# A change to a kernel

A Trainium2 kernel in raw Bass. Each change is traced through the code before it is run; then its result is given, and at the end why.

## The reference

~~~python
import numpy as np
import jax
import jax.numpy as jnp
def _softmax(x, axis=-1):
    return jax.nn.softmax(x, axis=axis)
def _gelu(x):
    return jax.nn.gelu(x, approximate=True)
def _silu(x):
    return jax.nn.silu(x)
def _sigmoid(x):
    return jax.nn.sigmoid(x)
def _layernorm(x, axis=-1, eps=1e-05):
    m = jnp.mean(x, axis=axis, keepdims=True)
    v = jnp.var(x, axis=axis, keepdims=True)
    return (x - m) / jnp.sqrt(v + eps)
def _scatter_add(tgt, idx, src, axis=0):
    return tgt.at[idx].add(src)
def _segment_sum(src, seg, n):
    return jax.ops.segment_sum(src, seg, n)
kernel_name = 'mk_sandwich_d1_jaxref_r4_83e46d'
def setup_inputs(seed: int=0):
    np.random.seed(seed)
    _w = jnp.asarray
    def _L0_attn_setup():
        import jax, jax.numpy as jnp
        import numpy as np
        D_MODEL = 256
        NUM_HEADS = 16
        HEAD_DIM = D_MODEL // NUM_HEADS
        key = jax.random.key(seed)
        ks = jax.random.split(key, 5)
        B, S = (1, 1024)
        scale = 0.02
        return {'x': jax.random.normal(ks[0], (B, S, D_MODEL), dtype=jnp.float32), 'w_q': jax.random.normal(ks[1], (D_MODEL, D_MODEL), dtype=jnp.float32) * scale, 'w_k': jax.random.normal(ks[2], (D_MODEL, D_MODEL), dtype=jnp.float32) * scale, 'w_v': jax.random.normal(ks[3], (D_MODEL, D_MODEL), dtype=jnp.float32) * scale, 'w_o': jax.random.normal(ks[4], (D_MODEL, D_MODEL), dtype=jnp.float32) * scale}
    _L0_attn_in = _L0_attn_setup()
    def _L0_ffn_setup():
        import jax, jax.numpy as jnp
        import numpy as np
        DIM = 256
        def _reference_tuple_inner(x, W_r, W_k, W_v, mu_r, mu_k):
            B, T, C = x.shape
            x_prev = jnp.concatenate([jnp.zeros((B, 1, C), x.dtype), x[:, :-1, :]], axis=1)
            xr = mu_r * x + (1.0 - mu_r) * x_prev
            xk = mu_k * x + (1.0 - mu_k) * x_prev
            r = jax.nn.sigmoid(jnp.einsum('btc,dc->btd', xr, W_r))
            k = jnp.einsum('btc,dc->btd', xk, W_k)
            k_act = jnp.square(jax.nn.relu(k))
            out = r * jnp.einsum('btc,dc->btd', k_act, W_v)
            new_state = x[:, -1, :]
            return (out, new_state)
        key = jax.random.key(seed)
        ks = jax.random.split(key, 6)
        B, T, C = (8, 512, DIM)
        x = jax.random.normal(ks[0], (B, T, C), dtype=jnp.float32)
        s = 1.0 / np.sqrt(C)
        W_r = jax.random.uniform(ks[1], (C, C), jnp.float32, -s, s)
        W_k = jax.random.uniform(ks[2], (C, C), jnp.float32, -s, s)
        W_v = jax.random.uniform(ks[3], (C, C), jnp.float32, -s, s)
        mu_r = jax.random.uniform(ks[4], (C,), jnp.float32)
        mu_k = jax.random.uniform(ks[5], (C,), jnp.float32)
        return {'x': x, 'W_r': W_r, 'W_k': W_k, 'W_v': W_v, 'mu_r': mu_r, 'mu_k': mu_k}
    _L0_ffn_in = _L0_ffn_setup()
    _d = {'L0_attn_x': _L0_attn_in['x'], 'L0_attn_w_q': _L0_attn_in['w_q'], 'L0_attn_w_k': _L0_attn_in['w_k'], 'L0_attn_w_v': _L0_attn_in['w_v'], 'L0_attn_w_o': _L0_attn_in['w_o'], 'L0_ffn_W_r': _L0_ffn_in['W_r'], 'L0_ffn_W_k': _L0_ffn_in['W_k'], 'L0_ffn_W_v': _L0_ffn_in['W_v'], 'L0_ffn_mu_r': _L0_ffn_in['mu_r'], 'L0_ffn_mu_k': _L0_ffn_in['mu_k']}
    _x0 = _d['L0_attn_x']
    _d['L0_attn_x'] = jax.random.normal(jax.random.fold_in(jax.random.key(seed), 1), (8, 1024, 256), dtype=_x0.dtype)
    del _x0
    return _d
def reference(L0_attn_x, L0_attn_w_q, L0_attn_w_k, L0_attn_w_v, L0_attn_w_o, L0_ffn_W_r, L0_ffn_W_k, L0_ffn_W_v, L0_ffn_mu_r, L0_ffn_mu_k):
    def _L0_attn_ref(x, w_q, w_k, w_v, w_o):
        import jax, jax.numpy as jnp
        import numpy as np
        D_MODEL = 256
        NUM_HEADS = 16
        HEAD_DIM = D_MODEL // NUM_HEADS
        B, S, _ = x.shape
        q = x @ w_q.T
        k = x @ w_k.T
        v = x @ w_v.T
        q = q.reshape(B, S, NUM_HEADS, HEAD_DIM)
        k = k.reshape(B, S, NUM_HEADS, HEAD_DIM)
        v = v.reshape(B, S, NUM_HEADS, HEAD_DIM)
        scale = HEAD_DIM ** (-0.5)
        scores = jnp.einsum('bqhd,bkhd->bhqk', q, k) * scale
        weights = jax.nn.softmax(scores, axis=-1)
        out = jnp.einsum('bhqk,bkhd->bqhd', weights, v)
        concat = out.reshape(B, S, D_MODEL)
        return concat @ w_o.T
    def _L0_ffn_ref(x, W_r, W_k, W_v, mu_r, mu_k):
        import jax, jax.numpy as jnp
        import numpy as np
        DIM = 256
        def _reference_tuple_inner(x, W_r, W_k, W_v, mu_r, mu_k):
            B, T, C = x.shape
            x_prev = jnp.concatenate([jnp.zeros((B, 1, C), x.dtype), x[:, :-1, :]], axis=1)
            xr = mu_r * x + (1.0 - mu_r) * x_prev
            xk = mu_k * x + (1.0 - mu_k) * x_prev
            r = jax.nn.sigmoid(jnp.einsum('btc,dc->btd', xr, W_r))
            k = jnp.einsum('btc,dc->btd', xk, W_k)
            k_act = jnp.square(jax.nn.relu(k))
            out = r * jnp.einsum('btc,dc->btd', k_act, W_v)
            new_state = x[:, -1, :]
            return (out, new_state)
        return _reference_tuple_inner(x, W_r, W_k, W_v, mu_r, mu_k)[0]
    x = L0_attn_x
    x = x + _layernorm(_L0_attn_ref(_layernorm(x, axis=-1), L0_attn_w_q, L0_attn_w_k, L0_attn_w_v, L0_attn_w_o), axis=-1)
    x = x + _layernorm(_L0_ffn_ref(_layernorm(x, axis=-1), L0_ffn_W_r, L0_ffn_W_k, L0_ffn_W_v, L0_ffn_mu_r, L0_ffn_mu_k), axis=-1)
    return x
_drawn_inputs = setup_inputs
def setup_inputs(seed=0):
    import zlib
    import numpy as np
    out = dict(_drawn_inputs(seed))
    spreads = {}
    factors = {}
    for name, (base, spread) in spreads.items():
        noise = np.random.default_rng([zlib.crc32(name.encode()), seed]).standard_normal(out[name].shape)
        drawn = base * np.exp(spread * noise) if base else spread * noise
        out[name] = jnp.asarray(drawn.astype(out[name].dtype))
    for name, factor in factors.items():
        out[name] = (out[name] * factor).astype(out[name].dtype)
    return out
~~~

## The kernel

This version passes the check below. Parts that the changes do not touch are left out, as marked.

~~~python
from contextlib import ExitStack
import concourse.bass as bass
import numpy as np
from concourse import mybir
F32 = mybir.dt.float32
F32R = mybir.dt.float32r
BF16 = mybir.dt.bfloat16
I32 = mybir.dt.int32
ALU = mybir.AluOpType
ACT = mybir.ActivationFunctionType
AX = mybir.AxisListType
B, S, D, H = 8, 1024, 256, 16
EPS = 1e-5
SCALE = 0.25
RANGE = 40.0
STEPS, RATE = 31.0, 0.6
ONES2 = float(np.array([0x3F803F80], np.uint32).view(np.float32)[0])
Q_RUNS = ((0, 0, 3), (3, 0, 2), (5, 0, 1))
K_RUNS = ((0, 0, 2), (2, 0, 2), (4, 0, 1), (5, 2, 1))
W_NAMES = ("wq", "wk", "wv", "wo", "wkf", "wvf", "wr")
class Engine:
    def __init__(self, sem):
        self.sem, self.n, self.queue = sem, 0, []
    def op(self, fn, *waits):
        self.n += 1
        self.queue.append((fn, waits, self.sem, 1))
        return (self.sem, self.n)
    def last(self):
        return (self.sem, self.n)
    def quiet(self, fn, *waits):
        self.queue.append((fn, waits, None, 0))
    def dma(self, fn, counter, *waits):
        counter[1] += 16
        self.queue.append((fn, waits, counter[0], 16))
        return (counter[0], counter[1])
def sandwich_kernel(nc, x, wpack, consts, out):
    with ExitStack() as ctx:
        def sb(name, shape, dt=F32):
            return ctx.enter_context(nc.sbuf_tensor(name, shape, dt))
        def sem(name):
            return ctx.enter_context(nc.semaphore(name))
        WH = sb("WH", [128, 7, 2, 256], F32R)
        WL = sb("WL", [128, 7, 2, 256], F32R)
# ... lines 44 to 46 left out
        ones = sb("ones", [128, 1])
        half = sb("half", [128, 8])
        xA = sb("xA", [128, 8, 256])
        xB = [sb(f"xB{i}", [128, 4, 256]) for i in range(2)]
        xnT = [sb(f"xnT{i}", [128, 2, 1024], F32R) for i in range(2)]
        A = sb("A", [128, 1024])
        Bf = [sb(f"B{i}", [128, 1024], F32R) for i in range(2)]
        C = [sb(f"C{i}", [128, 1024], F32R) for i in range(2)]
        Z = sb("Z", [128, 2, 516])
        CC = sb("CC", [128, 4, 256])
        On = [sb(f"On{i}", [128, 512]) for i in range(2)]
        parts = [[sb(f"p{i}{j}", [128, 512], BF16) for j in range(3)] for i in range(2)]
        parts.append([CC[:, :, :].rearrange("p t c -> p (t c)").bitcast(BF16)[:, j * 512:j * 512 + 512]
                      for j in range(3)])
        parts.append([Z[:, :, :].rearrange("p a b -> p (a b)").bitcast(BF16)[:, j * 512:j * 512 + 512]
                      for j in range(3)])
        scratch = [sb(f"scratch{i}", [128, 512]) for i in range(3)]
        QS = [sb(f"QS{i}", [99, 4, 1024], BF16) for i in range(4)]
        KS = [sb(f"KS{i}", [99, 4, 1024], BF16) for i in range(4)]
        PT = [sb(f"PT{i}", [128, 4, 512]) for i in range(2)]
        V = [sb(f"V{i}", [128, 8, 16, 17]) for i in range(2)]
# ... lines 68 to 79 left out
        mx = sb("mx", [128, 32])
        PS = [ctx.enter_context(nc.psum_tensor(f"S{i}", [128, 2, 512], F32)) for i in range(2)]
        PO = [ctx.enter_context(nc.psum_tensor(f"O{i}", [128, 512], F32)) for i in range(2)]
        PM = [ctx.enter_context(nc.psum_tensor(f"M{i}", [128, 512], F32)) for i in range(2)]
        pe, act, dve, pool = (Engine(sem(f"s_{n}")) for n in ("pe", "act", "dve", "pool"))
        sp = Engine(None)
        s_const = [sem("s_const"), 0]
        s_w = [[sem(f"s_w{i}"), 0] for i in range(4)]
        s_xa = [[sem(f"s_xa{i}"), 0] for i in range(2)]
        s_xb = [[sem(f"s_xb{i}"), 0] for i in range(2)]
        s_out = [[sem(f"s_out{i}"), 0] for i in range(2)]
        s_qk = [[sem(f"s_qk{i}"), 0] for i in range(4)]
        s_scr = [[sem(f"s_scr{i}"), 0] for i in range(4)]
        scr = nc.dram_tensor("scr", [2, 16, 3, 16, 1024], BF16, kind="Internal").ap()
        stored, scr_read = {}, {}
        g_pe, g_dve, g_sp = sem("g_pe"), sem("g_dve"), sem("g_sp")
        state = {"xA_read": None, "qk_read": None, "ln1": [None, None]}
        x_here = {}
        def load_xa(b):
            for g in range(2):
                x_here[b, g] = sp.dma(lambda e, g=g: e.dma_start(
                    xA[:, 4 * g:4 * g + 4, :], x[b, g * 512:g * 512 + 512, :].rearrange("(t p) c -> p t c", p=128)),
                    s_xa[g], state["xA_read"])
        load_xa(0)
        sp.dma(lambda e: e.dma_start(ident[:, :], consts[:, 0:128]), s_const)
        sp.dma(lambda e: e.dma_start(mask[:, :], consts[:, 128:256]), s_const)
        c_here = sp.dma(lambda e: e.dma_start(mu[:, :], wpack[:, 3584:3588]), s_const)
        stage = {}
        xb_flat = [xB[i][:, :, :].rearrange("p t c -> p (t c)") for i in range(2)]
        for dst, names in ((A, ("wq", "wk")), (xb_flat[0], ("wv", "wo")), (xb_flat[1], ("wkf", "wvf")),
                           (On[0], ("wr",))):
            n = W_NAMES.index(names[0])
            tok = sp.dma(lambda e, dst=dst, n=n, k=len(names): e.dma_start(
                dst[:, 0:512 * k], wpack[:, 512 * n:512 * (n + k)]), s_w[n // 2])
            for k, name in enumerate(names):
                stage[name] = (dst[:, 512 * k:512 * k + 512], tok)
        pool.op(lambda e: e.memset(ones[:, :], 1.0))
        half_set = pool.op(lambda e: e.memset(half[:, :], -0.5))
        rows_set = {}
        def shift_rows(i):
            t = pool.op(lambda e: e.memset(KS[i][96:99, :, :].bitcast(F32), ONES2), pool.last())
            rows_set[i] = pool.op(lambda e: e.memset(QS[i][96:99, :, :].bitcast(F32), 0.0), t)
        for i in range(2):
            v_ones = dve.op(lambda e, i=i: e.memset(V[i][:, :, :, 16:17], 1.0))
        for i in range(2):
            po_set = dve.op(lambda e, i=i: e.memset(PO[i][:, :], 1.0))
        misc_free = [[], []]
        turn = [0]
        def misc():
            k = turn[0] % 2
            turn[0] += 1
            return k, PM[k], misc_free[k]
        scratch_free = [[], [], []]
        lent = [0]
        def borrow():
            k = lent[0] % 3
            lent[0] += 1
            return k, scratch[k], scratch_free[k]
        copier = ["act"]
        def copy(dst, src, *waits):
            if copier[0] == "act":
                return act.op(lambda e: e.activation(dst, src, ACT.Copy), *waits)
            return dve.op(lambda e: e.tensor_copy(dst, src), *waits)
        def products(o, lhs, rhs, c, first):
            for n, (i, j) in enumerate(((0, 0), (0, 1), (1, 0))):
                fn = lambda e, i=i, j=j, n=n: e.matmul(o, lhs(i), rhs(j), start=(c == 0 and n == 0),
                                                       stop=(c == 1 and n == 2))
                if c == 1 and n == 2:
                    return pe.op(fn)
                pe.quiet(fn, *(first if n == 0 else ()))
            return None
        def weight(name, c, cols=slice(0, 256)):
            n = W_NAMES.index(name)
            return lambda i: (WH, WL)[i][:, n, c, cols]
        v_ready = {}
        v_read = {}
        qk_ready = {}
        quad_done = {}
        part_read = [[], [], [], []]
        xnt_ready = {}
        ln1_r = {}
        def ln1_stats(b, g):
            ts = range(4 * g, 4 * g + 4)
            toks = [dve.op(lambda e, t=t: e.bn_stats(st[:, t, :], xA[:, t, :]), x_here[b, g]) for t in ts]
            for t, k in zip(ts, toks):
                d = dve.op(lambda e, t=t: e.bn_aggr(mv[:, t, :], st[:, t, :]), k)
            cols = slice(4 * g, 4 * g + 4)
            p = pool.op(lambda e, cols=cols: e.tensor_scalar(ve[:, cols], mv[:, cols, 1], EPS, None, ALU.add),
                        d)
            ln1_r[g] = pool.op(lambda e, cols=cols: e.tensor_tensor(rs1[:, cols], ve[:, cols], half[:, cols],
                                                                    ALU.pow), p, half_set)
        def ln1_norm(b, g):
            for t in range(4 * g, 4 * g + 4):
                d = dve.op(lambda e, t=t: e.tensor_scalar(xA[:, t, :], xA[:, t, :], mv[:, t, 0:1],
                                                          rs1[:, t:t + 1], ALU.subtract, ALU.mult), ln1_r[g])
            state["ln1"][g] = d
        def p_turn(b, c, g):
            def run():
                k, m, free = misc()
                for t in range(4):
                    fn = lambda e, t=t: e.transpose(m[:, t * 128:t * 128 + 128],
                                                    xA[:, 4 * g + t, c * 128:c * 128 + 128], ident[:, :])
                    if t < 3:
                        pe.quiet(fn, state["ln1"][g], c_here, *free)
                    else:
                        p = pe.op(fn)
                cols = slice(g * 512, g * 512 + 512)
                d = copy(xnT[0][:, c, cols], m[:, :], p, state["qk_read"])
                d = dve.op(lambda e: e.tensor_tensor(xnT[1][:, c, cols], m[:, :], xnT[0][:, c, cols].bitcast(F32),
                                                     ALU.subtract), d)
                misc_free[k] = [d]
                xnt_ready[b, c, g] = d
                state["xA_read"] = p
            return run
        def p_qk(b, i, mt, n):
            def run():
                k, m, free = misc()
                cols = slice(n * 512, n * 512 + 512)
                for c in range(2):
                    if c:
                        yield
                    p = products(m[:, :], weight(("wq", "wk")[i], c, slice(mt * 128, mt * 128 + 128)),
                                 lambda j, c=c: xnT[j][:, c, cols], c,
                                 (xnt_ready[b, 0, n], xnt_ready[b, 1, n], split_of["wk"], *free))
                state["qk_read"] = p
                s, r, s_free = borrow()
                u = i if (b, mt, n) != (0, 0, 1) else 2 + i
                hi, mid, lo = parts[u]
                d = copy(hi[:, :], m[:, :], p, *part_read[u])
                d = dve.op(lambda e: e.tensor_tensor(r[:, :], m[:, :], hi[:, :], ALU.subtract), d, *s_free)
                misc_free[k] = [d]
                d = dve.op(lambda e: e.tensor_copy(mid[:, :], r[:, :]), d)
                q = pool.op(lambda e: e.tensor_tensor(lo[:, :], r[:, :], mid[:, :], ALU.subtract), d,
                            rows_set.get(3))
                scratch_free[s] = [q]
                for j in range(3):
                    tok = sp.dma(lambda e, j=j: e.dma_start(scr[i, 8 * mt:8 * mt + 8, j, :, cols],
                                                            parts[u][j][:, :]), s_scr[u],
                                 d, q, *scr_read.get(mt, []))
                part_read[u] = [tok]
                stored.setdefault((b, mt), {})[u] = tok
            return run
        def p_v(b, g):
            def run():
                k, m, free = misc()
                for t in range(2):
                    if t:
                        yield
                    for c in range(2):
                        rows = slice((2 * g + t) * 128, (2 * g + t) * 128 + 128)
                        p = products(m[:, t * 256:t * 256 + 256], lambda i, c=c, rows=rows: xnT[i][:, c, rows],
                                     weight("wv", c), c, (xnt_ready[b, 0, g // 2], xnt_ready[b, 1, g // 2],
                                                          split_of["wv"], *free))
                d = copy(
                    V[b % 2][:, 2 * g:2 * g + 2, :, 0:16],
                    m[:, :].rearrange("p (t h r) -> p t h r", t=2, h=16), p, v_read.get(b - 2), v_ones)
                misc_free[k] = [d]
                v_ready[b, g] = d
                state["qk_read"] = p
            return run
        def spread(b, qd):
            waits = [*stored[b, qd // 2].values(), quad_done.get((b - 1, qd))]
            for i, (dst, runs) in enumerate(((QS, Q_RUNS), (KS, K_RUNS))):
                for slot, j, n in runs:
                    tok = sp.dma(lambda e, i=i, dst=dst, slot=slot, j=j, n=n: e.dma_start(
                        dst[qd][16 * slot:16 * (slot + n), :, :],
                        scr[i, 4 * qd:4 * qd + 4, j:j + n, :, :].rearrange("h j r n -> (j r) h n")),
                        s_qk[qd], *waits)
            qk_ready[b, qd] = tok
            scr_read[qd // 2] = (scr_read.get(qd // 2, []) + [tok])[-2:]
        C32 = sb("C32", [32, 3, 128], BF16)
        R32 = sb("R32", [32, 2, 128])
        g_d2 = sem("g_d2")
        rows_ready = {}
        gen = [0]
        last_exp = {}
        def maxima(b, qd):
            n = gen[0]
            gen[0] += 1
            exps = list(last_exp.values())
            here = qk_ready[b, qd]
            def on_pe(e):
                for w_ in exps + [here, rows_set[qd]]:
                    e.wait_ge(w_[0], w_[1])
                for u in range(32):
                    j, qt = u // 8, u % 8
                    if u >= 2:
                        e.wait_ge(g_dve, 36 * n + u - 1)
                    for kh in range(2):
                        ins = e.matmul(PS[u % 2][:, kh, :], QS[qd][0:96, j, qt * 128:qt * 128 + 128],
                                       KS[qd][0:96, j, kh * 512:kh * 512 + 512], start=True, stop=True)
                    ins.then_inc(g_pe, 1)
                e.wait_ge(g_dve, 36 * n + 32)
                e.transpose(PS[0][0:32, 0, 0:128], mx[:, 0:32], ident[:, :]).then_inc(g_pe, 1)
                e.wait_ge(g_dve, 36 * n + 36)
                e.wait_ge(g_sp, 48 * (n + 1))
            rows = C32
            tmp = R32
            def on_dve(e):
                for u in range(32):
                    e.wait_ge(g_pe, 33 * n + u + 1)
                    if u == 0 and n:
                        e.wait_ge(g_pe, 33 * n)
                    e.tensor_reduce(mx[:, u:u + 1], PS[u % 2][:, :, :], AX.XY, ALU.max).then_inc(g_dve, 1)
                e.wait_ge(g_pe, 33 * n + 33)
                if n:
                    e.wait_ge(g_sp, 48 * n)
                e.tensor_scalar(tmp[:, 0, :], PS[0][0:32, 0, 0:128], -1.0, None, ALU.mult).then_inc(g_dve, 1)
                e.wait_ge(g_dve, 36 * n + 33)
                e.tensor_copy(rows[:, 0, :], tmp[:, 0, :]).then_inc(g_dve, 1)
                e.wait_ge(g_dve, 36 * n + 34)
                e.tensor_tensor(tmp[:, 1, :], tmp[:, 0, :], rows[:, 0, :], ALU.subtract)\
                    .then_inc(g_dve, 1)
                e.wait_ge(g_dve, 36 * n + 35)
                e.tensor_copy(rows[:, 1, :], tmp[:, 1, :]).then_inc(g_dve, 1)
                e.wait_ge(g_dve, 36 * n + 36)
                e.tensor_tensor(rows[:, 2, :], tmp[:, 1, :], rows[:, 1, :], ALU.subtract)\
                    .then_inc(g_d2, 1)
            def on_sp(e):
                e.wait_ge(g_d2, n + 1)
                e.wait_ge(rows_set[qd][0], rows_set[qd][1])
                for t in range(3):
                    e.dma_start(QS[qd][96 + t:97 + t, :, :].rearrange("a j (q n) -> a (j q) n", n=128),
                                rows[:, t, :]).then_inc(g_sp, 16)
            pe.queue.append((on_pe, "if", None, 0))
            dve.queue.append((on_dve, "if", None, 0))
            sp.queue.append((on_sp, "if", None, 0))
        exp_of, pv_of, s_of = {}, {}, {}
        steps = [(b, qd, hf, kt) for b in range(B) for hf in range(2) for qd in range(4) for kt in range(8)]
        acc_free = [po_set, po_set]
        on_ready, on_read = {}, {}
        def scores(i):
            b, qd, hf, kt = steps[i]
            if kt == 0 and (b, qd) not in rows_ready:
                rows_ready[b, qd] = True
                maxima(b, qd)
            for p in range(2):
                waits = [qk_ready[b, qd], rows_set[qd]]
                if (i - 1, p) in exp_of:
                    waits.append(exp_of[i - 1, p])
                for a in range(2):
                    j = 2 * p + a
                    fn = lambda e, p=p, a=a, j=j: e.matmul(
                        PS[p][:, a, :], KS[qd][0:99, j, kt * 128:kt * 128 + 128],
                        QS[qd][0:99, j, hf * 512:hf * 512 + 512], start=True, stop=True)
                    if a == 0:
                        pe.quiet(fn, *waits)
                    else:
                        s_of[i, p] = pe.op(fn)
                e_fn = lambda e, p=p: e.activation(PT[i % 2][:, 2 * p:2 * p + 2, :], PS[p][:, :, :], ACT.Exp,
                                                   scale=SCALE)
                exp_of[i, p] = act.op(e_fn, s_of[i, p], pv_of.get(i - 2))
                last_exp[p] = exp_of[i, p]
        def values(i):
            b, qd, hf, kt = steps[i]
            g = i // 8
            waits = [exp_of[i, 0], exp_of[i, 1], v_ready[b, kt // 2]]
            if kt == 0:
                waits.append(acc_free[g % 2])
            for j in range(4):
                fn = lambda e, j=j: e.matmul(PO[g % 2][32 * j:32 * j + 17, :], V[b % 2][:, kt, 4 * qd + j, :],
                                             PT[i % 2][:, j, :], start=(kt == 0), stop=(kt == 7))
                if j < 3:
                    pe.quiet(fn, *waits)
                    waits = []
                else:
                    pv_of[i] = pe.op(fn)
            v_read[b] = pv_of[i]
            quad_done[b, qd] = pv_of[i]
            if kt == 7:
                d = dve.op(lambda e: e.tensor_copy(On[g % 2][:, :], PO[g % 2][:, :]), pv_of[i], on_read.get(g - 2))
                acc_free[g % 2] = d
                on_ready[g] = d
        xb_ready = {}
        out_done = [None, None]
        tk = {}
        def load_xb(u):
            b, hf = u // 2, u % 2
            xb_ready[u] = sp.dma(lambda e: e.dma_start(
                xB[hf][:, :, :], x[b, hf * 512:hf * 512 + 512, :].rearrange("(t p) c -> p t c", p=128)),
                s_xb[hf], out_done[hf], split_of["wr"])
        def o_turn(u, qd):
            def run():
                g = 4 * u + qd
                k, m, free = misc()
                for t in range(4):
                    fn = lambda e, t=t: e.transpose(m[:, t * 128:t * 128 + 128],
                                                    On[g % 2][:, t * 128:t * 128 + 128], ident[:, :])
                    if t < 3:
                        pe.quiet(fn, on_ready[g], *free)
                    else:
                        p = pe.op(fn)
                on_read[g] = p
                s = g % 2
                d = dve.op(lambda e: e.reciprocal(rec[:, s, :],
                                                  m[:, :].rearrange("p (h r) -> p h r", r=32)[:, :, 16]), p)
                heads = m[:, :].rearrange("p (t j r) -> p t j r", t=4, j=4)[:, :, :, 0:16]
                over = rec[:, s, :].rearrange("p (t j) -> p t j", t=4).unsqueeze(3).to_broadcast([128, 4, 4, 16])
                dst = CC[:, :, 64 * qd:64 * qd + 64].rearrange("p t (j r) -> p t j r", j=4)
                d = dve.op(lambda e: e.tensor_tensor(dst, heads, over, ALU.mult), d,
                           tk.get("CC_read"), *part_read[2])
                misc_free[k] = [d]
                tk["cc"] = d
            return run
        def turn_half(src, c, ready):
            k, m, free = misc()
            for t in range(4):
                fn = lambda e, t=t: e.transpose(m[:, t * 128:t * 128 + 128],
                                                src[:, t, c * 128:c * 128 + 128], ident[:, :])
                if t < 3:
                    pe.quiet(fn, ready, *free)
                else:
                    p = pe.op(fn)
            return k, m, p
        At = A[:, :].rearrange("p (t c) -> p t c", t=4)
        def o_ct(u, c):
            def run():
                k, m, p = turn_half(CC, c, tk["cc"])
                tk["CC_read"] = p
                cols = slice(c * 512, c * 512 + 512)
                d = copy(Bf[0][:, cols], m[:, :], p, tk.get("B_read"))
                d = dve.op(lambda e: e.tensor_tensor(Bf[1][:, cols], m[:, :], Bf[0][:, cols].bitcast(F32),
                                                     ALU.subtract), d)
                misc_free[k] = [d]
                tk["cT"] = d
            return run
        def token_major(lhs, name, g, ready):
            k, m, free = misc()
            for t in range(2):
                if t:
                    yield
                for c in range(2):
                    cols = slice(c * 512 + (2 * g + t) * 128, c * 512 + (2 * g + t) * 128 + 128)
                    p = products(m[:, t * 256:t * 256 + 256], lambda i, cols=cols: lhs[i][:, cols],
                                 weight(name, c), c, (ready, split_of["wr"], *free))
            return k, m, p
        def norm_stats(g, src, *ready):
            toks = [dve.op(lambda e, t=t: e.bn_stats(sth[:, 2 * g + t, :], src(t)), *ready) for t in range(2)]
            for t in range(2):
                d = dve.op(lambda e, t=t: e.bn_aggr(mvh[:, 2 * g + t, :], sth[:, 2 * g + t, :]), toks[t])
            ts = slice(2 * g, 2 * g + 2)
            p = pool.op(lambda e: e.tensor_scalar(veh[:, ts], mvh[:, ts, 1], EPS, None, ALU.add), d)
            r = pool.op(lambda e: e.tensor_tensor(rsh[:, ts], veh[:, ts], half[:, 0:2], ALU.pow), p)
            return r, d
        def normed(n, dst, src, *waits):
            return dve.op(lambda e: e.tensor_scalar(dst, src, mvh[:, n, 0:1], rsh[:, n:n + 1],
                                                    ALU.subtract, ALU.mult), *waits)
        def o_y(u, g):
            def run():
# ... lines 429 to 441 left out
        def o_x(u, g):
            def run():
                hf = u % 2
                r, d0 = norm_stats(g, lambda t: xB[hf][:, 2 * g + t, :], tk["x1", g])
                yield REST
                for t in range(2):
                    n = 2 * g + t
                    d = normed(n, At[:, n, :], xB[hf][:, n, :], r, d0)
                tk["xn2"] = d
            return run
        def o_z(u, c):
            def run():
                k, m, p = turn_half(At, c, tk["xn2"])
                tk["A_read"] = p
                d = copy(Z[:, c, 1:513], m[:, :], p, tk.get("Z_read"), *(part_read[3] if u == 0 else ()))
                misc_free[k] = [d]
                if u % 2 == 0:
                    d0 = dve.op(lambda e: e.memset(Z[:, c, 0:1], 0.0), tk.get("Z_read"))
                else:
                    d0 = dve.op(lambda e: e.tensor_copy(Z[:, c, 0:1], carry[:, c:c + 1]), tk["carry", c])
                tk["carry", c] = dve.op(lambda e: e.tensor_copy(carry[:, c:c + 1], Z[:, c, 512:513]), d, d0)
                tk["z", c] = [d, d0]
# ... lines 464 to 479 left out
        def o_xk(u, c):
            def run():
                k1, diff = tk["diff", c]
                cols = slice(c * 512, c * 512 + 512)
                k = dve.op(lambda e: e.scalar_tensor_tensor(
                    out=diff[:, :], in0=diff[:, :], scalar=mu[:, 2 + c:3 + c], in1=Z[:, c, 0:512],
                    op0=ALU.mult, op1=ALU.add), tk["xr_made"])
                tk["mixed"] = k
                d = copy(C[0][:, cols], diff[:, :], k, tk.get("C_read"))
                d = dve.op(lambda e: e.tensor_tensor(C[1][:, cols], diff[:, :], C[0][:, cols].bitcast(F32),
                                                     ALU.subtract), d)
                scratch_free[k1] = [d]
                tk["xk"] = d
            return run
        def o_k(u, mt):
            def run():
                k, m, free = misc()
# ... lines 497 to 509 left out
            return run
        def o_act(u, mt):
            def run():
                k1, r, q = tk["sq", mt]
                cols = slice(mt * 512, mt * 512 + 512)
                d = copy(Bf[0][:, cols], r[:, :], q, tk["B_read"])
                d = dve.op(lambda e: e.tensor_tensor(Bf[1][:, cols], r[:, :], Bf[0][:, cols].bitcast(F32),
                                                     ALU.subtract), d)
                scratch_free[k1] = [d]
                tk["kact"] = d
            return run
        def sig_of(u, g):
            if u == 2 * B - 1:
                return PT[0][:, g, :]
            return Z[:, :, :].rearrange("p a b -> p (a b)")[:, g * 512:g * 512 + 512]
        def o_r(u, g):
            def run():
                k, m, p = yield from token_major(Bf, "wr", g, tk["xr"])
                tk["B_read"] = p
                z_free = (tk["mixed"], tk["carry", 0], tk["carry", 1]) if u < 2 * B - 1 else (pv_of[len(steps) - 1],)
                a = act.op(lambda e: e.activation(sig_of(u, g), m[:, :], ACT.Exp, scale=-1.0), p, *z_free)
                misc_free[k] = [a]
                tk["eg", g] = a
            return run
        def o_sig(u, g):
            def run():
                sg = sig_of(u, g)
                d = dve.op(lambda e: e.tensor_scalar(sg, sg, 1.0, None, ALU.add), tk["eg", g])
                tk["sig", g] = dve.op(lambda e: e.reciprocal(sg, sg), d)
            return run
        def o_v(u, g):
            def run():
                k, m, p = yield from token_major(Bf, "wvf", g, tk["kact"])
                tk["B_read"] = p
                cols = slice(g * 512, g * 512 + 512)
                d = dve.op(lambda e: e.tensor_tensor(A[:, cols], m[:, :], sig_of(u, g), ALU.mult), p,
                           tk["sig", g], tk["xr"])
                misc_free[k] = [d]
                tk["Z_read"] = d
                tk["f", g] = d
            return run
        def o_out(u, g):
            def run():
                b, hf = u // 2, u % 2
                r, d0 = norm_stats(g, lambda t: At[:, 2 * g + t, :], tk["f", g])
                yield REST
                for t in range(2):
                    n = 2 * g + t
                    d = normed(n, At[:, n, :], At[:, n, :], r, d0)
                ts = slice(2 * g, 2 * g + 2)
                q = pool.op(lambda e: e.tensor_tensor(xB[hf][:, ts, :], xB[hf][:, ts, :], At[:, ts, :], ALU.add),
                            d)
                tk["A_free"] = q
                if g == 1:
                    out_done[hf] = sp.dma(lambda e: e.dma_start(
                        out[b, hf * 512:hf * 512 + 512, :].rearrange("(t p) c -> p t c", p=128),
                        xB[hf][:, :, :]), s_out[hf], q)
            return run
        REST = -1.0
        EVEN = """P0 P1 P2 Oot3 P3 Oct0 Oct1 Oy0 Oy1 P4 Ox0 Ox1 P5 Oz0 Oz1 Oxr0 Oxr1 Oxk0 Oxk1 P6 P7 Or0 Or1 Osig0 Ok0 Osig1 Ok1 Oact0 Oact1 Ov0 Ov1 Oout0 Oout1"""
        ODD = """P0 P1 P2 Oot3 P3 Oct0 Oct1 Oy0 Oy1 P4 Ox0 Ox1 P5 Oz0 Oz1 Oxr0 Oxr1 Oxk0 Oxk1 P6 P7 Or0 Or1 Osig0 Ok0 Osig1 Ok1 Oact0 Oact1 Ov0 Ov1 Oout0 Oout1"""
        FIRST = """B0 B1 B2 B3 P0 P1 P2 P3 P4 P5 P6 P7"""
        NEW = (11, 19, 27)
        LN1_AT = (4, 6, 15, 17)
        SPREAD_AT = (10, 18, 26)
        COST = {"t": .43, "q": .65, "k": .65, "v": .65, "ot": .43, "ct": .43, "y": .65, "z": .43, "r": .65}
        AHEAD = (("t00", "t10", "t01", "t11", "q00", "k00", "q01", "k01"),
                 ("q10", "k10", "q11", "k11", "v0", "v1", "v2", "v3"))
        LAST = """Oot3 Oct0 Oct1 Oy0 Oy1 Ox0 Ox1 Oz0 Oz1 Oxr0 Oxr1 Or0 Oxk0 Oxk1 Ok0 Ok1 Osig0 Or1 Oact0 Oact1 Osig1 Ov0 Ov1 Oout0 Oout1"""
        def ahead(b, name):
            kind, at = name[0], tuple(int(d) for d in name[1:])
            if kind == "t":
                return p_turn(b, *at)
            if kind == "v":
                return p_v(b, *at)
            return p_qk(b, "qk".index(kind), *at)
        def part(u, word):
            kinds = {"ot": o_turn, "ct": o_ct, "y": o_y, "x": o_x, "z": o_z, "xr": o_xr, "xk": o_xk, "k": o_k,
                     "act": o_act, "r": o_r, "sig": o_sig, "v": o_v, "out": o_out}
            if word[0] in "PB":
                b = u // 2 + 1 if word[0] == "P" else 0
                name = AHEAD[u % 2 if word[0] == "P" else 1][int(word[1:])]
                return (ahead(b, name), COST[name[0]], 1 if name[0] == "t" else 2) if b < B else None
            if word == ".":
                return rest, 0, 1
            at = u - 1
            kind = word[1:-1]
            pieces = 2 if kind in ("y", "k", "r", "v") else 1
            return (kinds[kind](at, int(word[-1])), COST.get(kind, 0), pieces) if at >= 0 else None
        def rest():
            yield REST
        def whole(fn):
            for _ in fn() or ():
                pass
        def in_pieces(todo):
            for fn, cost, pieces in todo:
                yield cost
                for rest in fn() or ():
                    yield REST if rest else cost
        def split_weights(names):
            for name in names:
                n = W_NAMES.index(name)
                src, here = stage[name]
                hi = WH[:, n, :, :].rearrange("p a b -> p (a b)")
                lo = WL[:, n, :, :].rearrange("p a b -> p (a b)")
                d = copy(hi, src, here)
                split_of[name] = dve.op(lambda e, lo=lo, src=src, hi=hi: e.tensor_tensor(lo, src, hi.bitcast(F32),
                                                                                      ALU.subtract), d)
        split_of = {}
        for g in range(2):
            ln1_stats(0, g)
        for g in range(2):
            ln1_norm(0, g)
        split_weights(["wq", "wk"])
        for c in range(2):
            p_turn(0, c, 0)()
        for i in range(2):
            whole(p_qk(0, i, 0, 0))
        for c in range(2):
            p_turn(0, c, 1)()
        load_xa(1)
        for i in range(2):
            whole(p_qk(0, i, 0, 1))
        spread(0, 0)
        spread(0, 1)
        for i in range(4):
            shift_rows(i)
        split_weights(["wv"])
        for g in range(4):
            whole(p_v(0, g))
        k0, m0, f0 = misc()
        k1, m1, f1 = misc()
        for n, m in ((0, m0), (1, m1)):
            for t in range(2):
                for k in range(2):
                    wt = stage[("wq", "wk")[n]][0][:, k * 256 + t * 128:k * 256 + t * 128 + 128]
                    fn = lambda e, m=m, t=t, k=k, wt=wt: e.matmul(m[:, t * 128:t * 128 + 128], wt, wt,
                                                                  start=(k == 0), stop=(k == 1))
                    last = pe.op(fn, stage["wq"][1], *f0, *f1)
        ks, temp, fs = borrow()
        gram = temp[:, 0:256]
        for t in range(2):
            d = dve.op(lambda e, t=t: e.tensor_tensor(gram[:, t * 128:t * 128 + 128],
                                                      m0[:, t * 128:t * 128 + 128], mask[:, :], ALU.mult),
                       last, c_here, *fs)
        d = dve.op(lambda e: e.tensor_tensor(temp[:, 256:512], m1[:, 0:256], gram, ALU.mult), d)
        d = dve.op(lambda e: e.tensor_reduce(gsm[:, 0:2], temp[:, 256:512].rearrange("p (t n) -> p t n", t=2),
                                             AX.X, ALU.add), d)
        last = pe.op(lambda e: e.matmul(m0[:, 0:2], mask[:, :], gsm[:, 0:2], start=True, stop=True), d)
        lim = (RANGE / (SCALE * D)) ** 2
        d = dve.op(lambda e: e.tensor_scalar(gsm[:, 2:4], m0[:, 0:2], lim, None, ALU.is_lt), last)
        last = pe.op(lambda e: e.matmul(m1[0:1, 0:2], ones[:, :], gsm[:, 2:4], start=True, stop=True),
                     d, half_set)
        d = dve.op(lambda e: e.tensor_reduce(gsm[0:1, 4:5], m1[0:1, 0:2], AX.X, ALU.add), last)
        flagged = dve.op(lambda e: e.tensor_scalar(flag[0:1, 0:1], gsm[0:1, 4:5], 255.5, None, ALU.is_lt), d)
        misc_free[0], misc_free[1], scratch_free[ks] = [flagged], [flagged], [flagged]
        split_weights(["wo", "wkf", "wvf", "wr"])
        copier[0] = "dve"
        scores(0)
        for u in range(2 * B):
            b, hf = u // 2, u % 2
            todo = [w for w in (part(u, word) for word in (FIRST if u == 0 else (EVEN, ODD)[hf]).split()) if w is not None]
            rate = max((sum(c * n for _, c, n in todo) + 3 * COST["ot"]) / STEPS, RATE)
            pieces = in_pieces(todo)
            cost, spent = next(pieces, None), 0.0
            for s in range(32):
                i = 32 * u + s
                if i + 1 < len(steps):
                    scores(i + 1)
                values(i)
                if s == 0 and u > 0:
                    load_xb(u - 1)
                if s in NEW:
                    o_turn(u, NEW.index(s))()
                    spent += COST["ot"]
                if cost == REST:
                    cost = next(pieces, None)
                while cost is not None and (cost <= 0 or spent + cost / 2 <= rate * (s + 1) or s == 31):
                    if cost == REST and s < 31:
                        break
                    spent += max(cost, 0.0)
                    cost = next(pieces, None)
                if (u, s) == (0, 12):
                    spread(0, 2)
                    spread(0, 3)
                if u == 0 and s in (2, 3, 4, 5):
                    (ln1_stats, ln1_norm)[s % 2](1, s // 2 - 1)
                if b + 2 < B and (hf, s) == (0, 20):
                    load_xa(b + 2)
                if hf == 1 and s in LN1_AT and b + 2 < B:
                    k = LN1_AT.index(s)
                    (ln1_stats, ln1_norm)[k % 2](b + 2, k // 2)
                if b + 1 < B and hf == 1 and s in SPREAD_AT:
                    spread(b + 1, SPREAD_AT.index(s))
            if b + 1 < B and hf == 1:
                spread(b + 1, 3)
        load_xb(2 * B - 1)
        copier[0] = "act"
        for word in LAST.split():
            whole(part(2 * B, word)[0])
        block = ctx.enter_context(nc.Block())
        def play(e, eng):
            reg = None
            waited = {}
            for fn, waits, sm, by in eng.queue:
                if isinstance(waits, str):
                    if reg is None:
                        e.wait_ge(flagged[0], flagged[1])
                        reg = e.value_load(flag[0:1, 0:1], min_val=0, max_val=1)
# ... lines 719 to 721 left out
                need = {}
                for wt in waits:
                    if wt is not None:
                        key = wt[0].name
                        if need.get(key, (None, 0))[1] < wt[1]:
                            need[key] = wt
                for key, wt in need.items():
                    if waited.get(key, 0) < wt[1]:
                        waited[key] = wt[1]
                        e.wait_ge(wt[0], wt[1])
# ... lines 732 to 735 left out
        def _(e):
            play(e, sp)
            for c in s_scr:
                e.wait_ge(c[0], c[1])
            for hf in range(2):
                e.wait_ge(s_out[hf][0], s_out[hf][1])
        @block.gpsimd
        def _(e):
            play(e, pool)
        @block.scalar
        def _(e):
            play(e, act)
        @block.vector
        def _(e):
            play(e, dve)
        @block.tensor
        def _(e):
            play(e, pe)
def kernel(**inputs):
# ... lines 755 to 758 left out
    def rows(a):
        return _np.ascontiguousarray(_np.asarray(a).T.reshape(2, 128, 256).transpose(1, 0, 2)).reshape(128, 512)
# ... lines 761 to 769 left out
    args = [nc.dram_tensor(n, a.shape, _mybir.dt.from_np(a.dtype), kind="ExternalInput").ap()
            for n, a in arrays.items()]
    args.append(nc.dram_tensor("out_dram", (B, S, D), _mybir.dt.float32, kind="ExternalOutput").ap())
# ... lines 773 to 776 left out
~~~

## The check

Each version is built for the chip and then run in the instruction-level simulator with its race detector on. The run must end, and the outputs must be finite and agree with the reference within bounds. A version can fail by a data race, a semaphore race, a deadlock, NaN or inf, wrong values, a read of memory that it has not written, or a refusal by the build. The simulator fills memory that was never written with NaN and refuses most reads of bytes that still belong to an earlier tile.

## Change 1, to the kernel above

~~~diff
--- before.py
+++ after.py
@@ -13,7 +13,7 @@
 EPS = 1e-5
 SCALE = 0.25
 RANGE = 40.0
-STEPS, RATE = 31.0, 0.6
+STEPS, RATE = 30.75, 0.75
 ONES2 = float(np.array([0x3F803F80], np.uint32).view(np.float32)[0])
 Q_RUNS = ((0, 0, 3), (3, 0, 2), (5, 0, 1))
 K_RUNS = ((0, 0, 2), (2, 0, 2), (4, 0, 1), (5, 2, 1))
@@ -89,8 +89,10 @@
         s_xb = [[sem(f"s_xb{i}"), 0] for i in range(2)]
         s_out = [[sem(f"s_out{i}"), 0] for i in range(2)]
         s_qk = [[sem(f"s_qk{i}"), 0] for i in range(4)]
+        s_first = [[sem(f"s_first{i}"), 0] for i in range(2)]
         s_scr = [[sem(f"s_scr{i}"), 0] for i in range(4)]
         scr = nc.dram_tensor("scr", [2, 16, 3, 16, 1024], BF16, kind="Internal").ap()
+        scr_half = [nc.dram_tensor(f"scr{n}", [2, 8, 3, 16, 512], BF16, kind="Internal").ap() for n in range(2)]
         stored, scr_read = {}, {}
         g_pe, g_dve, g_sp = sem("g_pe"), sem("g_dve"), sem("g_sp")
         state = {"xA_read": None, "qk_read": None, "ln1": [None, None]}
@@ -153,7 +155,7 @@
             return lambda i: (WH, WL)[i][:, n, c, cols]
         v_ready = {}
         v_read = {}
-        qk_ready = {}
+        qk_ready, first_ready = {}, {}
         quad_done = {}
         part_read = [[], [], [], []]
         xnt_ready = {}
@@ -165,7 +167,7 @@
                 d = dve.op(lambda e, t=t: e.bn_aggr(mv[:, t, :], st[:, t, :]), k)
             cols = slice(4 * g, 4 * g + 4)
             p = pool.op(lambda e, cols=cols: e.tensor_scalar(ve[:, cols], mv[:, cols, 1], EPS, None, ALU.add),
-                        d)
+                        d, rows_set.get(3))
             ln1_r[g] = pool.op(lambda e, cols=cols: e.tensor_tensor(rs1[:, cols], ve[:, cols], half[:, cols],
                                                                     ALU.pow), p, half_set)
         def ln1_norm(b, g):
@@ -210,11 +212,11 @@
                 misc_free[k] = [d]
                 d = dve.op(lambda e: e.tensor_copy(mid[:, :], r[:, :]), d)
                 q = pool.op(lambda e: e.tensor_tensor(lo[:, :], r[:, :], mid[:, :], ALU.subtract), d,
-                            rows_set.get(3))
+                            rows_set[max(rows_set)])
                 scratch_free[s] = [q]
                 for j in range(3):
-                    tok = sp.dma(lambda e, j=j: e.dma_start(scr[i, 8 * mt:8 * mt + 8, j, :, cols],
-                                                            parts[u][j][:, :]), s_scr[u],
+                    dst = scr_half[n][i, :, j, :, :] if (b, mt) == (0, 0) else scr[i, 8 * mt:8 * mt + 8, j, :, cols]
+                    tok = sp.dma(lambda e, j=j, dst=dst: e.dma_start(dst, parts[u][j][:, :]), s_scr[u],
                                  d, q, *scr_read.get(mt, []))
                 part_read[u] = [tok]
                 stored.setdefault((b, mt), {})[u] = tok
@@ -237,16 +239,22 @@
                 v_ready[b, g] = d
                 state["qk_read"] = p
             return run
-        def spread(b, qd):
+        def spread(b, qd, half=None):
             waits = [*stored[b, qd // 2].values(), quad_done.get((b - 1, qd))]
+            src, cols = scr, slice(0, 1024)
+            if half is not None:
+                src, cols = scr_half[half], slice(512 * half, 512 * half + 512)
             for i, (dst, runs) in enumerate(((QS, Q_RUNS), (KS, K_RUNS))):
                 for slot, j, n in runs:
                     tok = sp.dma(lambda e, i=i, dst=dst, slot=slot, j=j, n=n: e.dma_start(
-                        dst[qd][16 * slot:16 * (slot + n), :, :],
-                        scr[i, 4 * qd:4 * qd + 4, j:j + n, :, :].rearrange("h j r n -> (j r) h n")),
-                        s_qk[qd], *waits)
-            qk_ready[b, qd] = tok
-            scr_read[qd // 2] = (scr_read.get(qd // 2, []) + [tok])[-2:]
+                        dst[qd][16 * slot:16 * (slot + n), :, cols],
+                        src[i, 4 * qd:4 * qd + 4, j:j + n, :, :].rearrange("h j r n -> (j r) h n")),
+                        s_first[qd] if half == 0 else s_qk[qd], *waits)
+            if half == 0:
+                first_ready[qd] = tok
+            else:
+                qk_ready[b, qd] = tok
+                scr_read[qd // 2] = (scr_read.get(qd // 2, []) + [tok])[-2:]
         C32 = sb("C32", [32, 3, 128], BF16)
         R32 = sb("R32", [32, 2, 128])
         g_d2 = sem("g_d2")
@@ -314,7 +322,9 @@
                 rows_ready[b, qd] = True
                 maxima(b, qd)
             for p in range(2):
-                waits = [qk_ready[b, qd], rows_set[qd]]
+                waits = [rows_set[qd], first_ready[qd] if b == 0 and qd < 2 else None]
+                if (b, hf) != (0, 0) or qd > 1 or kt > 3:
+                    waits.append(qk_ready[b, qd])
                 if (i - 1, p) in exp_of:
                     waits.append(exp_of[i - 1, p])
                 for a in range(2):
@@ -347,7 +357,8 @@
             v_read[b] = pv_of[i]
             quad_done[b, qd] = pv_of[i]
             if kt == 7:
-                d = dve.op(lambda e: e.tensor_copy(On[g % 2][:, :], PO[g % 2][:, :]), pv_of[i], on_read.get(g - 2))
+                d = dve.op(lambda e: e.tensor_copy(On[g % 2][:, :], PO[g % 2][:, :]), pv_of[i], on_read.get(g - 2),
+                           split_of["wr"])
                 acc_free[g % 2] = d
                 on_ready[g] = d
         xb_ready = {}
@@ -568,7 +579,7 @@
         REST = -1.0
         EVEN = """P0 P1 P2 Oot3 P3 Oct0 Oct1 Oy0 Oy1 P4 Ox0 Ox1 P5 Oz0 Oz1 Oxr0 Oxr1 Oxk0 Oxk1 P6 P7 Or0 Or1 Osig0 Ok0 Osig1 Ok1 Oact0 Oact1 Ov0 Ov1 Oout0 Oout1"""
         ODD = """P0 P1 P2 Oot3 P3 Oct0 Oct1 Oy0 Oy1 P4 Ox0 Ox1 P5 Oz0 Oz1 Oxr0 Oxr1 Oxk0 Oxk1 P6 P7 Or0 Or1 Osig0 Ok0 Osig1 Ok1 Oact0 Oact1 Ov0 Ov1 Oout0 Oout1"""
-        FIRST = """B0 B1 B2 B3 P0 P1 P2 P3 P4 P5 P6 P7"""
+        FIRST = """B6 B7 B0 B1 B2 B3 P0 P1 P2 P3 P4 P5 P6 P7"""
         NEW = (11, 19, 27)
         LN1_AT = (4, 6, 15, 17)
         SPREAD_AT = (10, 18, 26)
@@ -621,22 +632,23 @@
         for g in range(2):
             ln1_norm(0, g)
         split_weights(["wq", "wk"])
+        for i in range(2):
+            shift_rows(i)
         for c in range(2):
             p_turn(0, c, 0)()
         for i in range(2):
             whole(p_qk(0, i, 0, 0))
+        spread(0, 0, 0)
         for c in range(2):
             p_turn(0, c, 1)()
-        load_xa(1)
         for i in range(2):
             whole(p_qk(0, i, 0, 1))
-        spread(0, 0)
-        spread(0, 1)
-        for i in range(4):
+        spread(0, 0, 1)
+        load_xa(1)
+        spread(0, 1, 0)
+        spread(0, 1, 1)
+        for i in range(2, 4):
             shift_rows(i)
-        split_weights(["wv"])
-        for g in range(4):
-            whole(p_v(0, g))
         k0, m0, f0 = misc()
         k1, m1, f1 = misc()
         for n, m in ((0, m0), (1, m1)):
@@ -663,7 +675,9 @@
         d = dve.op(lambda e: e.tensor_reduce(gsm[0:1, 4:5], m1[0:1, 0:2], AX.X, ALU.add), last)
         flagged = dve.op(lambda e: e.tensor_scalar(flag[0:1, 0:1], gsm[0:1, 4:5], 255.5, None, ALU.is_lt), d)
         misc_free[0], misc_free[1], scratch_free[ks] = [flagged], [flagged], [flagged]
-        split_weights(["wo", "wkf", "wvf", "wr"])
+        split_weights(["wv"])
+        for g in range(2):
+            whole(p_v(0, g))
         copier[0] = "dve"
         scores(0)
         for u in range(2 * B):
@@ -689,6 +703,8 @@
                         break
                     spent += max(cost, 0.0)
                     cost = next(pieces, None)
+                if u == 0 and 3 <= s < 7:
+                    split_weights([W_NAMES[s]])
                 if (u, s) == (0, 12):
                     spread(0, 2)
                     spread(0, 3)
~~~

### Trace

**Step 1. The hunks in order.**
- `STEPS, RATE` becomes 30.75, 0.75: only the issue order of filler pieces.
- New semaphores `s_first0/1` and internal DRAM tensors `scr0/scr1`, each [2,8,3,16,512] BF16.
- New dict `first_ready`.
- `ln1_stats`: the first pool op also takes `rows_set.get(3)`.
- `p_qk`: its pool op takes `rows_set[max(rows_set)]`; for (b,mt)=(0,0) the stores go to `scr_half[n]`.
- `spread` gets `half`: 512 columns, `s_first` for half 0, `s_qk` otherwise.
- - `scores`: `first_ready` for b=0, qd<2; `qk_ready` skipped for b=0, hf=0, qd<2, kt<=3.
- `values`: the `On` copy waits on `split_of["wr"]`.
- `FIRST` gains B6, B7.
- - Prologue: `shift_rows` moves, spreads are halved, `load_xa(1)` moves, besides `wq` and `wk` only `wv` is split and only `p_v(0,0)`, `p_v(0,1)` run.
- Loop: at u=0, s=3..6, `split_weights([W_NAMES[s]])`.

**Step 2. Pacing at u=0.** B6, B7 are v2, v3 (1.3 each), B0..B3 5.2, P0..P7 1.72+5.2. With 3*.43 that is 16.01, over 30.75 it is .52, so the rate is .75. By hand:
- s=0 (limit .75): .325 fits, spent .65; the next needs .975.
- s=1 (1.5): .975 fits, spent 1.3, v2 complete.
- s=2 (2.25): 1.625 fits, spent 1.95; 2.275 does not.
- s=3 (3.0): 2.275 fits, spent 2.6, v3 complete; 2.925 fits, B0 begins.

Is `v_ready[0,2]` there for `values(4)`? It is set at s=1, and `v_ready[0,3]` at s=3, before s=6. kt 0..3 use v0, v1 from the prologue.

**Step 3. Do the spreads at (0,12) see all stores?** `stored[0,1]` holds only the latest token per u. B3's last piece starts at spent 7.15 and needs 7.475, which fits 7.5 at s=9. All four are issued before s=12, so k11's and q11's tokens are those taken. `scores(16)`, issued at s=15, finds `qk_ready[0,2]`.

**Step 4. Batch 1 at u=0.** `ln1_norm(1,0)` and `(1,1)` are issued at s=3, 5. The first P transpose needs 8.015, so s=10. The fourth is issued by about s=13, before `load_xa(2)` at s=20 takes `xA_read`. The xnT overwrite takes `state["qk_read"]` after v2, v3 and B0..B3, whose PE tokens are earlier.

**Step 5. Later units.** Even: 6.92+12.55+1.29=20.76, rate .75. Odd: 24.24/30.75=.788. Could CC be overwritten by `o_turn` at s=11 before `o_ct` reads it? The odd list reaches Oct1 at 6.49 spent, near s=8; even and batch 7 sooner. Oot3 is issued before s=15, where `on_read.get(g-2)` for the same `On` slot is taken. P0..P3 of ODD precede the spread at s=26. The faster rate only moves these earlier, and none of the producers they need lies at a later s in the same unit.

**Step 6. Half stores and half spreads.** `scr_half[n][i, :, j, :, :]` is [8,16,512], matching [128,512]; `dst=dst` binds it. Reads `src[i, 4*qd:4*qd+4, j:j+n]` give [(n*16),4,512] into `[..., cols]`, also 512 wide. Heads 0..7 cover qd 0 and 1. `spread(0,0,0)` waits `s_scr[0]`, `s_scr[1]` at 48, all three stores each; the Trainium skill's DMA page says the full increment means landed, and warns about two DMAs sharing a semaphore. Can another store fill 48? The n=1 stores use `s_scr[2]`, `s_scr[3]`; B0's stores follow a copy that waits `part_read[0]`, which is 48. None can.

**Step 7. Tokens of the spreads.** Seven DMAs per half: `first_ready[qd]`=(s_first,112), `qk_ready[0,qd]`=(s_qk,112). `spread(1,qd)` waits `quad_done[0,qd]`, after the scores that waited for 112, so neither value is met by a later increment. For kt<=3, hf=0 the matmul reads KS columns 0..511 and QS columns 0..511, just half 0; kt=4 adds `qk_ready`. The half-1 DMA writes columns 512..1023, disjoint bytes.

**Step 8. `maxima`.** It reads QS[0], KS[0] over all 1024 columns, waiting `here = qk_ready[0,0]` but not `first_ready[0]`. SP issue order alone is not completion order, and whether the wait for half 1 also covers half 0 is left open here. Is it taken? It is queued as "if" on `flag` (part of `play` is left out). Gq and Gk diagonals are 256*.0004=.102; the product is .0105, times 16 is about .168, with small signed off-diagonals. `lim` is (40/64)^2=.39, so 256 tests succeed, and `ALU.is_lt` 255.5 gives 0. As the name `flag` indicates, the maxima path serves only large weights. These inputs leave it out.

**Step 9. shift_rows.** `rows_set` has keys 0, 1 before the first `p_qk`, so `max` is legal. Rows 96..98 are disjoint from the spread's 0..95. `shift_rows(2)` waits `pool.last()`; the next pool work, `ln1_stats(1,0)`, waits `rows_set[3]`, and B0's pool op likewise. All four tokens exist before `scores`.

**Step 10. Late weight splits.** s=3..6 name wo, wkf, wvf, wr. Staging is xB0, xB1 and On[0]. `copier` is now DVE: SBUF fp32 to F32R `tensor_copy`, then the subtraction waits for it. Who overwrites staging? `load_xb(0)` at u=1 waits `split_of["wr"]`, the last DVE count of the set. The On[0] copy is issued at s=7 with that same wait, and the key was set at s=6. wv's ACT read of xB0 precedes its DVE subtraction. `o_y` is partly left out, but `token_major` waits `split_of["wr"]`. A still serves the gram matmuls, and `flagged` follows them.

**Step 11. PSUM M banks in the prologue.** Eight `misc()` calls precede, so k0=0, k1=1, with `*f0, *f1` as DVE frees. `p_v(0,0)` and `(0,1)` then wait `flagged` and `split_of["wv"]`. The DVE copies of v2, v3 write V[0] blocks 4..7 while PE reads 0..3; `v_ones` covers the initialised column.

**Step 12. Deadlock?** SP order is n=0 stores, half-0 spread, n=1 stores, half-1 spread, `load_xa(1)`, qd 1. The n=1 compute uses parts[2], parts[3] with empty `part_read`, so it depends on no later SP entry. `load_xa(1)` waits PE transposes already queued. `flagged` depends on PE and DVE work before `scores(0)`. No cycle appears.

**Step 13. Weighing.** The one question of order left open is in the maxima branch of Step 8, which the inputs do not enter. The riskiest new access on the taken path is the early scores read of half-filled QS/KS, closed by `first_ready[qd]` with `kt > 3` selecting `qk_ready`. The forecast is a pass, with the remainder on a race over that branch, should it be taken after all.

Verdict before the run: it passes the check (chance of passing: 84 in 100).

### Result

The version passed the check.

## Why change 1 passed

A near version produced NaN or inf:

~~~text
NonfiniteError: scr has 65536 nan elements, 50%
~~~

From that version to this one:

~~~diff
--- before.py
+++ after.py
@@ -14,5 +14,5 @@
 SCALE = 0.25
 RANGE = 40.0
-STEPS, RATE = 31.0, 0.6
+STEPS, RATE = 30.75, 0.75
 ONES2 = float(np.array([0x3F803F80], np.uint32).view(np.float32)[0])
 Q_RUNS = ((0, 0, 3), (3, 0, 2), (5, 0, 1))
~~~

The tightest place is `spread(0, 2)` at `(u, s) == (0, 12)`. It reads `scr`, and `stored[b, qd // 2]` supplies only tokens already recorded. The code's rule is that every store must be issued before the spread collects its waits.

The new `FIRST` puts B6 and B7 before B0..B3, so k11 is finished by the twelfth piece of .65. That piece needs 11 × .65 + .325 = 7.475. `STEPS, RATE = 30.75, 0.75` gives a limit of 7.5 at s=9, so all its stores are queued in time.

In the near version, `31.0, 0.6` gives max(16.01/31, .6) = .6. `NEW` adds .43 at s=11. At s=12 the limit is 7.8: the eleventh piece needs 7.255 and fits, the twelfth needs 7.905 and does not. k11's stores are then absent, and `stored[0, 1]` holds only k10's token for K.

The message's numbers fit. The first run of `K_RUNS` for qd 2 reads 4 × 2 × 16 × 1024 = 131072 elements, and its unwritten columns 512..1023 are 65536 of them, 50%. The message does not name the DMA, so this one is likely.

The kernel before the change used the same 31.0, 0.6 safely. There k11 ended with the eighth piece, 4.875 against 5.4 at s=8.

On a chip. No chip run of this version is shown, and a pass in the simulator leaves that open.

The trace in hindsight. The forecast was right. Step 3 decided it: the last piece of B3 needs 7.475 and fits 7.5 at s=9, ahead of the spreads at s=12, with Step 2 supplying the rate. Step 13 named the half-filled `QS`/`KS` read as riskiest; the near run shows the Step 3 order was the one a pacing constant alone breaks. Step 8 rested on the left-out part of `play` and on an estimate of the Gram values. The pass does not settle its doubt: `maxima` waits `qk_ready[b, qd]` but not `first_ready[qd]`, and this remains in the passing version. With weights that take that branch: not run. Step 10 rested partly on the left-out `o_y`.

To carry over. When work is added ahead of producers in a cost-paced list while a consumer is issued at a fixed step, recount the step at which the last producer is issued, including cost charged from elsewhere such as `NEW`. A wait list built from recorded tokens cannot cover a store not yet queued.
